# A change to a kernel

A Trainium2 kernel in raw Bass. Each change is traced through the code before it is run; then its result is given, and at the end why.

## The inputs

The reference program's inputs, by name, type and shape:

~~~text
x: float32 [384, 1024]
src: int32 [6528]
dst: int32 [6528]
edge_type_5: int32 [6528]
L0_gnn_edge_type_weights: float32 [4]
L0_gnn_wq: float32 [1024, 1024]
L0_gnn_bq: float32 [1024]
L0_gnn_wk: float32 [1024, 1024]
L0_gnn_bk: float32 [1024]
L0_gnn_wv: float32 [1024, 1024]
L0_gnn_bv: float32 [1024]
L0_gnn_wiq: float32 [1024, 1024]
L0_gnn_biq: float32 [1024]
L0_gnn_wik: float32 [1024, 1024]
L0_gnn_bik: float32 [1024]
L0_gnn_wiv: float32 [1024, 1024]
L0_gnn_biv: float32 [1024]
L0_gnn_wo: float32 [1024, 1024]
L0_gnn_bo: float32 [1024]
L0_ffn_clip_x: float32 [1]
L0_ffn_clip_down: float32 [1]
L0_ffn_w_gate: float32 [352, 1024]
L0_ffn_w_up: float32 [352, 1024]
L0_ffn_w_down: float32 [1024, 352]
~~~

## The kernel

This version passes the check below. Parts that the changes do not touch are left out, as marked.

~~~python
from contextlib import ExitStack
import concourse.bass as bass
from concourse import mybir
F32 = mybir.dt.float32
F32R = mybir.dt.float32r
BF16 = mybir.dt.bfloat16
F16 = mybir.dt.float16
I32 = mybir.dt.int32
I8 = mybir.dt.int8
ALU = mybir.AluOpType
ACT = mybir.ActivationFunctionType
X_AXIS = mybir.AxisListType.X
AXES = (X_AXIS, mybir.AxisListType.XY)
P = 128
N = 384
NT = N // P
C = 1024
KT = C // P
D = 64
HC = C // 2
E = 6528
EC = 56
GROUPS = 13
LISTS = 3
PER_LIST = E // P // LISTS
I_F = 352
I_TILES = [(0, P), (P, P), (2 * P, I_F - 2 * P)]
IT = len(I_TILES)
RING = 4
STAGE = 4
PIECES = [slice(q * C // 4, (q + 1) * C // 4) for q in range(4)]
CV, CIV, CQ, CK, CPAIR, CO = 0, 8, 16, 24, 32, 48
CHUNKS = 56
BACK = 31
AHEAD = 2
TURNED_BACK = (4, 5, 6, 7)
MAGIC = 1.5 * 2.0 ** 23
HALF = 1536.0
HALF_BITS = 0x6600
NO_EDGE = -1e30
LEAST_WEIGHT = 1e-30
QMAX = 127.0
LN_EPS = 1e-5
ROOT_C = 32.0
SCALE = 1.0 / D ** 0.5
BIAS_V, BIAS_Q, BIAS_K, BIAS_IQ, BIAS_IK, BIAS_IV = (KT * i for i in range(6))
def gnn_ffn(nc, x, weights, biases, bias_o, edge_cols, edge_rows, edge_w, clips,
            w_gate_up, w_down, codes, out):
    with ExitStack() as ctx:
        def sb(name, shape, dt):
            return ctx.enter_context(nc.sbuf_tensor(name, shape, dt))
        def sem(name):
            return ctx.enter_context(nc.semaphore(name))
        X = sb("X", [P, NT, C], F32)
        XT = [sb(f"XT{i}", [P, KT, N], F32R) for i in range(2)]
        AT = [sb(f"AT{i}", [P, KT, N], F32R) for i in range(2)]
        QT = [sb(f"QT{i}", [P, KT, N], F32R) for i in range(2)]
        V2 = sb("V2", [P, NT, C], F32)
        stage = sb("stage", [P, STAGE, C], F32)
        ring = [sb(f"ring{i}", [P, RING, C], F32R) for i in range(2)]
        scratch = sb("scratch", [P, 3 * NT * N], F32)
        PT = [[sb(f"PT{h}{i}", [P, NT, N], F32R) for i in range(2)] for h in range(2)]
        Q2 = [[sb(f"Q2{b}{i}", [P, N], F32R) for i in range(2)] for b in range(2)]
        K2 = [sb(f"K2{i}", [P, N], F32R) for i in range(2)]
        ROWS = [slice(h * D, h * D + D) for h in range(2)]
        VA = [sb(f"VA{h}", [P, NT, P], F32R) for h in range(2)]
        guT = sb("guT", [P, KT, 2 * I_F], BF16)
        wdN = sb("wdN", [P, KT, I_F], BF16)
        ident = sb("ident", [P, P], F32)
        wide = sb("wide", [P, 5 * P], BF16)
        tri = sb("tri", [P, P], BF16)
        place = sb("place", [P, EC], I32)
        last_stats = sb("last_stats", [P, 3, 6], F32)
        bounds = sb("bounds", [P, 4], F32)
        bias = sb("bias", [P, 6 * KT], F32)
        edges = sb("edges", [P, 3, EC], I32)
        erow = sb("erow", [2 * EC, P], I32)
        rows = sb("rows", [2 * EC, P], F16)
        sel = sb("sel", [2 * EC, EC], F16)
        later = sb("later", [P, 8, P], BF16)
        turner = sb("turner", [P, P], F16)
        minus = sb("minus", [P, 1], F32)
        eps = sb("eps", [P, 1], F32)
        unclip = sb("unclip", [P, 1], F32)
        scaled_inv = sb("scaled_inv", [P, NT], F32)
        fsc = sb("fsc", [P, 3, 2 * 4, 2], F32)
        ecol = sb("ecol", [P, 8, EC], F32)
        dup = sb("dup", [P, EC], F32)
        diag = sb("diag", [P, P], F32)
        ew = sb("ew", [P, 8, 4], F32)
        clip = sb("clip", [P, 4, 2], F32)
        stats = sb("stats", [P, NT, 2, 6], F32)
        mv = sb("mv", [P, NT, 2], F32)
        rs = sb("rs", [P, 7, NT], F32)
        sums = sb("sums", [P, 3], F32)
# ... lines 96 to 101 left out
        PS = ctx.enter_context(nc.psum_tensor("PS", [P, 8, HC], F32))
        PROJ, TPOSE, OUT = 0, 2, 1
        def score_bank(p, h, m):
            return 2 + h * NT + m if p < 7 else 2 + (2 * m + h) % 4
        def turn_bank(p, h, m):
            return 2 + h * NT + m if p < 7 else 2 + (h * NT + m) % 4
        INNER_V = ((7, 6, 5), (0, 1, 4))
        KEYS = 4
# ... lines 110 to 113 left out
        FFN_BUF = (2, 0, 1, 2, 0, 1, 0, 1)
        FFN_LANDED = (32, 32, 32, 48, 64, 64, 96, 80)
        SM = [scratch[:, h * NT * N:(h + 1) * NT * N].rearrange("p (t n) -> p t n", t=NT) for h in range(2)]
# ... lines 117 to 130 left out
        row_part = [V2[:, m, 0:HC] for m in range(NT)]
        blank = scratch[:, 3 * C:3 * C + N].rearrange("p (a n) -> p a n", a=1)
        tables = [scratch[:, 0:NT * N], scratch[:, NT * N:2 * NT * N],
                  PT[0][0][:, :, :].rearrange("p t n -> p (t n)").bitcast(F32)]
        mask_flat = scratch[:, 2 * NT * N:3 * NT * N]
        gu_ps = PS[:, 2, :].bitcast(F16).rearrange("p (k i) -> p k i", k=KT)
        DN_BANK = (6, 2, 0)
        wdT = stage[:, 2:4, :].rearrange("p s c -> p (s c)").bitcast(BF16)[:, 0:IT * C].rearrange("p (i c) -> p i c", i=IT)
        def dn_ps(i):
            return PS[:, DN_BANK[i], :].bitcast(BF16)
        WO, GATE, UP, DOWN, RED = ((0, 6), (7, 4), (5, (2, 4))), (2, 5, 1), (0, 7, 3), ((6, 2, 3, 4), (0, 5, 1, 7)), (5, 4)
        DIRECT, SPREAD = (5, 1, 7), 2
        ROW_PIECES = (slice(0, HC // 2), slice(HC // 2, HC))
        TURNED = ((1, 0, 7), (3, 6, 4))
        V_BANK = (7, 6, 0, 1, 0, 1, 0, 1)
        FIRST = (4, 5, 6, 0, 1, 2, 3, 7)
        def x_turned(k):
            return PS[:, k, 0:N].rearrange("p (m n) -> p m n", m=NT) if k < 7 else PS[:, 4:4 + NT, N:HC]
        xt_tile = [[XT[i][:, k, :].rearrange("p (m n) -> p m n", m=NT) for k in range(KT)] for i in range(2)]
        def wo_chunk(c):
            if c < RING:
                return [ring[i][:, c, :] for i in range(2)]
            area, at_c = (QT, (c - RING) * C) if c < 7 else (AT, 0)
            return [area[i][:, :, :].rearrange("p k n -> p (k n)")[:, at_c:at_c + C] for i in range(2)]
        def turned(hf, m):
            return PS[:, TURNED[hf][m], :].rearrange("p (k n) -> p k n", k=4)
# ... lines 157 to 160 left out
        x_in = [sem(f"x_in{i}") for i in range(NT)]
        edges_in = sem("edges_in")
        small_in = sem("small_in")
        bc_in = sem("bc_in")
        bo_added = sem("bo_added")
        consts = sem("consts")
        dve_chain = sem("dve_chain")
        act_chain = sem("act_chain")
        sums_in = sem("sums_in")
        var_ready = sem("var_ready")
        root_ready = sem("root_ready")
        y_ready = sem("y_ready")
        t_full = sem("t_full")
        t_high = sem("t_high")
        t_low = sem("t_low")
        proj_high = sem("proj_high")
        proj_low = sem("proj_low")
        acc_free = sem("acc_free")
        rows_ready = sem("rows_ready")
        cols_ready = sem("cols_ready")
        blank_ready = sem("blank_ready")
        kind_ready = sem("kind_ready")
        codes_blank = [sem(f"codes_blank{b}") for b in range(LISTS)]
        place_ready = sem("place_ready")
        scattered = [sem(f"scattered{b}") for b in range(LISTS)]
        code_back = [sem(f"code_back{b}") for b in range(LISTS)]
        pool_chain = sem("pool_chain")
        key_full = sem("key_full")
        key_used = sem("key_used")
        ffn_in = [sem(f"ffn_in{i}") for i in range(3)]
        iv_full = sem("iv_full")
# ... lines 192 to 240 left out
        class Chain:
            def __init__(self, eng, s):
                self.eng, self.sem, self.n = eng, s, 0
            def link(self, ins):
                ins.then_inc(self.sem, 1)
                self.n = self.n + 1
            def join(self):
                self.eng.wait_ge(self.sem, self.n)
            def step(self, ins):
                self.link(ins)
                self.join()
        block = ctx.enter_context(nc.Block())
        @block.sync
        def _(sp):
            def load(c, slot):
                sp.dma_start(stage[:, slot, :], weights[bass.ds(c, 1), :, :].rearrange("c p n -> p (c n)")
                             ).then_inc(stage_in[slot], 16)
            def load_ffn(s, taken):
                if taken:
                    sp.wait_ge(ffn_evac, taken)
                i, j = s // 4, s % 4
                buf = FFN_BUF[s]
                if j < IT:
                    sp.dma_start(gu_in[buf], w_gate_up[IT * i + j:IT * i + j + 1, :, :].rearrange(
                        "s p (b n) -> p (s b) n", b=2)).then_inc(ffn_in[buf], 16)
                sp.dma_start(dn_in[buf], w_down[s:s + 1, :, :].rearrange("s p n -> p (s n)")
                             ).then_inc(ffn_in[buf], 16)
            for t in range(NT):
                sp.dma_start(X[:, t, :], x[t * P:(t + 1) * P, :]).then_inc(x_in[t], 16)
            for c in range(STAGE):
                load(c, c)
            sp.wait_ge(blank_ready, 1)
            for b in range(LISTS):
                sp.dma_start(codes[b].rearrange("(m p n) -> p m n", m=NT, p=P), blank.to_broadcast([P, NT, N])
                             ).then_inc(codes_blank[b], 16)
            def chunks(first, last):
                with sp.Fori(first // STAGE, last // STAGE) as i:
                    for j in range(STAGE):
                        sp.wait_ge(w_low, STAGE * i + (j - STAGE + 1))
                        load(STAGE * i + j, j)
            def next_chunk(c):
                sp.wait_ge(w_low, c - STAGE + 1)
                load(c, c % STAGE)
# ... lines 284 to 311 left out
        def _(pool):
# ... lines 313 to 332 left out
            pool.affine_select(out=turner[:, :], in_=turner[:, :], compare_op=ALU.not_equal, fill=1.0,
                               base=0, pattern=[[-1, P]], channel_multiplier=1).then_inc(consts, 1)
            pool.memset(blank, 0.0).then_inc(blank_ready, 1)
            chain = Chain(pool, pool_chain)
            chain.step(pool.affine_select(out=sel[:, :], in_=sel[:, :], compare_op=ALU.not_equal, fill=float(N),
                                          base=0, pattern=[[-1, EC]], channel_multiplier=1))
            pool.affine_select(out=sel[:, :], in_=sel[:, :], compare_op=ALU.not_equal, fill=1.0,
                               base=-EC, pattern=[[-1, EC]], channel_multiplier=1).then_inc(rows_ready, 1)
            SRC, DST, KEY, TYP, NEG, VAL, SPARE = range(7)
# ... lines 342 to 344 left out
            chain.link(pool.tensor_copy(ecol[:, DST, :], edges[:, 1, :]))
            chain.step(pool.tensor_scalar(ecol[:, TYP, :], edges[:, 2, :], 4.0, -1.0, ALU.min, ALU.add))
            chain.link(pool.tensor_scalar(ecol[:, KEY, :], ecol[:, SRC, :], float(N), None, ALU.mult))
            chain.step(pool.tensor_scalar(ecol[:, NEG, :], ecol[:, TYP, :], 0.0, 4.0, ALU.is_lt, ALU.mult))
            chain.link(pool.tensor_tensor(ecol[:, KEY, :], ecol[:, KEY, :], ecol[:, DST, :], ALU.add))
            chain.step(pool.tensor_tensor(ecol[:, TYP, :], ecol[:, TYP, :], ecol[:, NEG, :], ALU.add))
            pool.sem_inc(cols_ready, 1)
            def edge_values():
                parts = (VAL, NEG, SPARE, SPARE + 1)
                pool.wait_ge(kind_ready, 1)
                for w, to in enumerate(parts):
                    chain.link(pool.tensor_scalar(ecol[:, to, :], ecol[:, TYP, :], float(w), ew[:, 5, w:w + 1],
                                                  ALU.is_equal, ALU.mult))
                chain.join()
                chain.link(pool.tensor_tensor(ecol[:, VAL, :], ecol[:, VAL, :], ecol[:, NEG, :], ALU.add))
                chain.step(pool.tensor_tensor(ecol[:, SPARE, :], ecol[:, SPARE, :], ecol[:, SPARE + 1, :], ALU.add))
                chain.step(pool.tensor_tensor(ecol[:, VAL, :], ecol[:, VAL, :], ecol[:, SPARE, :], ALU.add))
            def low(c, slot):
                pool.wait_ge(w_high, c + 1)
                for piece in PIECES:
                    ins = pool.tensor_tensor(ring[1][:, slot, piece], stage[:, slot % STAGE, piece],
                                             ring[0][:, slot, piece].bitcast(F32), ALU.subtract)
                ins.then_inc(w_low, 1)
            pool.wait_ge(y_ready, NT + 1)
            for c in range(CIV + 1):
                low(c, c % RING)
            edge_values()
            low(CIV + 1, (CIV + 1) % RING)
            pool.wait_ge(place_ready, 1)
            for i in range(PER_LIST):
                for b in range(LISTS):
                    t = b * PER_LIST + i
                    if i:
                        pool.wait_ge(scattered[b], 16 * i)
                    else:
                        pool.wait_ge(codes_blank[b], 16)
                    pool.indirect_dma_start(codes[b].rearrange("(n a) -> n a", a=1),
                                            bass.IndirectOffsetOnAxis(ap=place[:, t:t + 1], axis=0),
                                            ecol[:, VAL, t:t + 1], None, bounds_check=N * N - 1, oob_is_err=False
# ... lines 384 to 394 left out
            def spare_low(c):
                pool.wait_ge(w_high, c + 1)
                high, low_part = wo_chunk(c - CO)
                pool.tensor_tensor(low_part, stage[:, c % STAGE, :], high.bitcast(F32), ALU.subtract).then_inc(w_low, 1)
            def pair_v(u):
                for h, r in enumerate(ROWS):
                    if u:
                        pool.wait_ge(o_full, 2 * u + h - 1)
                    pool.tensor_copy(VA[h][:, :, r], V2[:, :, u * P + h * D:u * P + h * D + D]).then_inc(vp_high, 1)
                    pool.wait_ge(vp_high, 2 * u + h + 1)
                    pool.sem_inc(vp_seen, 1)
                    pool.tensor_tensor(VA[h][:, :, ROWS[1 - h]], V2[:, :, u * P + h * D:u * P + h * D + D],
                                       VA[h][:, :, r].bitcast(F32), ALU.subtract).then_inc(vp_low, 1)
            pair_v(0)
            for c in range(CPAIR + 4, 40):
# ... lines 410 to 421 left out
            for m in range(NT):
                pool.wait_ge(row_scaled, m + 1)
                for cs in ROW_PIECES:
                    pool.tensor_tensor(X[:, m, cs], row_part[m][:, cs], X[:, m, cs], ALU.add).then_inc(row_out, 1)
        @block.scalar
        def _(act):
            chain = Chain(act, act_chain)
            act.dma_start(edges[:, :, :], edge_cols).then_inc(edges_in, 16)
            act.dma_start(erow[:, :], edge_rows).then_inc(edges_in, 16)
            act.dma_start(bias[:, :], biases).then_inc(small_in, 16)
            act.dma_start(ew[:, 0, :], edge_w.rearrange("(a n) -> a n", a=1).to_broadcast([P, 4])
                          ).then_inc(small_in, 16)
# ... lines 434 to 437 left out
            def high(c2, c, slot):
                act.wait_ge(stage_in[slot % STAGE], 16 * (c2 + 1))
                act.wait_ge(w_used, c + 1)
                act.activation(ring[0][:, slot, :], stage[:, slot % STAGE, :], ACT.Copy).then_inc(w_high, 1)
            def spare_high(c):
                act.wait_ge(stage_in[c % STAGE], 16 * (c // STAGE + 1))
                act.wait_ge(w_used, RING + (CO if c == CHUNKS - 1 else CO - 1))
                act.activation(wo_chunk(c - CO)[0], stage[:, c % STAGE, :], ACT.Copy).then_inc(w_high, 1)
            def t_take(tau, bank, dst):
                act.wait_ge(t_full, tau + 1)
                act.activation(dst, PS[:, bank, 0:N], ACT.Copy).then_inc(t_high, 1)
            def root(var, m):
                act.activation(rs[:, 1, m:m + 1], var, ACT.Sqrt, scale=0.25, bias=eps[:, 0:1]).then_inc(root_ready, 1)
            act.wait_ge(var_ready, 1)
            root(mv[:, 0, 1:2], 0)
# ... lines 453 to 469 left out
            def early(dst, chunk0, bias0):
                with act.Fori(0, 2) as i:
                    for j in range(4):
                        high(i + ((chunk0 + AHEAD + j) // STAGE), 4 * i + (chunk0 + AHEAD + j), (j + AHEAD) % RING)
                        act.wait_ge(w_used, 4 * i + (RING + chunk0 + j + 1))
                        act.activation(dst[0][:, bass.ds(4 * i + j, 1), :].rearrange("p k n -> p (k n)"),
                                       PS[:, PROJ + j % 2, 0:N], ACT.Identity,
                                       bias=bias[:, bass.ds(4 * i + (bias0 + j), 1)]).then_inc(proj_high, 1)
            act.wait_ge(small_in, 3 * 16)
            def ffn_take(s):
                i, j = s // 4, s % 4
                act.wait_ge(ffn_q, s + 1)
                act.activation(wdN[:, s, :], dn_half[FFN_BUF[s]], ACT.Identity, bias=minus[:, 0:1]).then_inc(down_packed, 1)
                if j < IT:
                    i0, iw = I_TILES[j]
                    act.wait_ge(ffn_full, IT * i + j + 1)
                    act.activation(guT[:, :, I_F * i + i0:I_F * i + i0 + iw], gu_ps[:, :, 0:iw], ACT.Identity,
                                   bias=minus[:, 0:1]).then_inc(ffn_evac, 1)
            for s in range(8):
                high((s + AHEAD) // STAGE, s + AHEAD, (s + AHEAD) % RING)
                if s == 1:
                    chain.step(act.activation(ew[:, 1, :], ew[:, 0, :], ACT.Abs))
                    chain.step(act.activation(ew[:, 2, :], ew[:, 1, :], ACT.Exp, scale=-1.0))
                elif s == 2:
                    act.activation(ew[:, 3, :], ew[:, 2, :], ACT.Ln, bias=1.0).then_inc(soft_in, 1)
                elif s == 3:
                    act.activation(clip[:, 1, :], clip[:, 0, :], ACT.Exp, scale=-1.0).then_inc(soft_in, 1)
                elif s == 7:
                    ffn_take(0)
                act.wait_ge(w_used, RING + s + 1)
                act.activation(AT[0][:, s, :], PS[:, V_BANK[s], 0:N], ACT.Identity,
                               bias=bias[:, BIAS_V + s:BIAS_V + s + 1]).then_inc(proj_high, 1)
            for s in range(8):
                high((s + CIV + AHEAD) // STAGE, s + CIV + AHEAD, (s + AHEAD) % RING)
# ... lines 504 to 508 left out
                    for m in range(NT):
                        if m < NT - 1:
                            act.wait_ge(iv_full, 2 * (s // 4) + m + 1)
                        else:
                            act.wait_ge(w_used, RING + CIV + s + 1)
                        act.activation(V2[:, m, s // 4 * HC:(s // 4 + 1) * HC], PS[:, INNER_V[s // 4][m], :], ACT.Copy
                                       ).then_inc(acc_free, 1)
            early(QT, CQ, BIAS_Q)
            early(AT, CK, BIAS_K)
            def q_high(t):
                act.wait_ge(w_used, 2 * t + (RING + CPAIR + 1))
                act.activation(Q2[t % 2][0][:, :], PS[:, PROJ, 0:N], ACT.Identity,
                               bias=bias[:, BIAS_IQ + t:BIAS_IQ + t + 1]).then_inc(proj_high, 1)
            def k_high(t):
                act.wait_ge(w_used, 2 * t + (RING + CPAIR + 2))
                act.activation(K2[0][:, :], PS[:, PROJ + (t < 2), 0:N], ACT.Identity,
                               bias=bias[:, BIAS_IK + t:BIAS_IK + t + 1]).then_inc(proj_high, 1)
            def exps(p, h):
                act.wait_ge(greatest_in, 2 * p + h + 1)
                for m in range(NT):
                    ins = act.activation(SM[h][:, m, :], SM[h][:, m, :], ACT.Exp, scale=-1.0,
                                         bias=smx[:, 0, h * NT + m:h * NT + m + 1],
                                         accum_out=smx[:, 2, h * NT + m:h * NT + m + 1])
                ins.then_inc(exp_done, 1)
            def o_take(u, h):
                r = slice(h * D, h * D + D)
                act.wait_ge(o_full, 2 * u + h + 1)
                act.activation(XT[0][r, u, :], PS[r, OUT, 0:N], ACT.Identity,
                               bias=bias[r, BIAS_IV + u:BIAS_IV + u + 1]).then_inc(o_high, 1)
            def probs_high(u, h):
                for m in range(NT):
                    t_take(6 * u + (KT + h * NT + m), turn_bank(u, h, m), PT[h][0][:, m, :])
            def pair_high(c):
                high(c // STAGE, c, c % RING)
# ... lines 543 to 591 left out
            for m in range(NT):
# ... lines 593 to 597 left out
                if m < NT - 1:
                    act.wait_ge(mean_ready, m + 1)
                    act.activation(V2[:, m, :], X[:, m, :], ACT.Identity, bias=nmean[:, m:m + 1]).then_inc(centred, 1)
                    act.wait_ge(centred, m + 1)
                    act.wait_ge(inv_ready, m + 1)
# ... lines 603 to 619 left out
            def down_take(i):
                iw = I_TILES[i][1]
                act.wait_ge(down_full, i + 1)
                act.activation(wdT[0:iw, i, :], dn_ps(i)[0:iw, :], ACT.Copy).then_inc(down_ready, 1)
# ... lines 624 to 639 left out
        def _(pe):
            pe.sem_inc(w_used, RING)
            pe.wait_ge(consts, 11)
            def keep_clock(n, columns=slice(0, N), bank=0):
                for _ in range(n):
                    pe.matmul(PS[:, bank, columns], wide[:, 0:P], wide[:, 0:columns.stop - columns.start],
                              start=True, stop=True)
# ... lines 647 to 658 left out
            def passes(outs, lhs, rhs, start, stop):
                for n, (a, b) in enumerate(((0, 0), (0, 1), (1, 0))):
                    ins = pe.matmul(outs, lhs[a], rhs[b], start=start and n == 0, stop=stop and n == 2,
                                    skip_group_check=True)
                return ins
            def begin(c, a):
                pe.wait_ge(w_low, c + 1)
                if a is not None:
                    pe.wait_ge(proj_low, a + 1)
            def part(slot, bank, src, ks):
                w = [ring[i][:, slot, :].rearrange("p (k o) -> p k o", k=KT) for i in range(2)]
                for k in ks:
                    ins = passes(PS[:, PROJ + bank, 0:N], [w[i][:, k, :] for i in range(2)],
                                 [src[i][:, k, :] for i in range(2)], k == 0, k == KT - 1)
                return ins
            def finish(ins):
                ins.then_inc(w_used, 1)
            def project(c, a, slot, src):
                begin(c, a)
                finish(part(slot, slot % 2, src, range(KT)))
            def ffn_turn(s):
                if s % 4 == IT:
                    return
                n = IT * (s // 4) + s % 4
                pe.wait_ge(ffn_q, s + 1)
                if n:
                    pe.wait_ge(ffn_evac, n)
                buf, iw = FFN_BUF[s], I_TILES[s % 4][1]
                for k in range(KT):
                    ins = pe.transpose(gu_ps[:, k, 0:iw], gu_half[buf][0:iw, k // 4, k % 4 * P:(k % 4 + 1) * P],
                                       turner[0:iw, 0:iw])
                ins.then_inc(ffn_full, 1)
            def keys(g):
                if g > 1:
                    pe.wait_ge(key_used, g - 1)
                for n in range(4):
                    e = 4 * g + n
                    ins = pe.matmul(PS[:, KEYS + g % 2, n * P:(n + 1) * P],
                                    sel[:, e:e + 1].to_broadcast([2 * EC, P]), rows[:, :], start=True, stop=True,
                                    skip_group_check=True)
                ins.then_inc(key_full, 1)
# ... lines 700 to 703 left out
                def rest(n):
                    k = FIRST[n]
                    if s == 0:
                        pe.wait_ge(t_low, 2 + n + 1)
                    pe.matmul(outs, w[0][:, k, :], XT[1][:, k, :], start=False, stop=False, skip_group_check=True)
                def low_weight(n):
                    k = FIRST[n]
                    return pe.matmul(outs, w[1][:, k, :], XT[0][:, k, :], start=False, stop=n == KT - 1,
                                     skip_group_check=True)
# ... lines 713 to 740 left out
            for c in range(8):
                i, j = c // 4, c % 4
                pe.wait_ge(w_low, CIV + c + 1)
                if i == 0:
                    pe.wait_ge(proj_low, 2 * j + 4)
                w = [ring[s][:, c % RING, :].rearrange("p (k o) -> p k o", k=2) for s in range(2)]
                for m in range(NT):
                    if c == 0 and m == 2:
                        pe.wait_ge(key_used, 13)
                    if c == 4 and m == 0:
                        pe.wait_ge(proj_low, 8 + 2)
                    for k2 in range(2):
                        k = 2 * j + k2
# ... lines 754 to 756 left out
                        ins.then_inc(iv_full, 1)
                finish(ins)
                if c < 6:
                    ffn_turn(c + 2)
            pe.wait_ge(acc_free, NT + 1)
            project(CQ, 8, 0, XT)
            pe.wait_ge(acc_free, 2 * NT)
            for c in range(CQ + 1, CK):
                project(c, c - CQ + 8, c % RING, XT)
            with pe.Fori(0, 2) as i:
                for j in range(4):
                    project(4 * i + (CK + j), 4 * i + (16 + j), j, XT)
            def score(p, tiles):
                for m in tiles:
                    for n, (a, b) in enumerate(((0, 0), (0, 1), (1, 0))):
                        for h, r in enumerate(ROWS):
                            ins = pe.matmul(PS[:, score_bank(p, h, m), 0:N], Q2[p % 2][a][r, m * P:(m + 1) * P],
                                            K2[b][r, :], start=n == 0, stop=n == 2)
                            if n == 2:
                                ins.then_inc(s_full[h], 1)
            def turn_probs(u, h):
                pe.wait_ge(p_ready, 2 * u + h + 1)
                for m in range(NT):
                    if u == 7 and (h, m) > (1, 0):
                        pe.wait_ge(t_low, 2 + KT + 6 * u + m)
                    for n in range(NT):
                        ins = pe.transpose(PS[:, turn_bank(u, h, m), n * P:(n + 1) * P],
                                           SM[h][:, n, m * P:(m + 1) * P], ident[:, :])
                    ins.then_inc(t_full, 1)
            def weigh(u, h):
                pe.wait_ge(vp_low, 2 * u + h + 1)
                if u or h:
                    pe.wait_ge(o_low, 2 * u + h)
                pe.wait_ge(t_low, 2 + KT + 6 * u + NT * (h + 1))
                for m in range(NT):
                    for s in range(2):
                        ins = pe.matmul(PS[:, OUT, 0:N], VA[h][:, m, :], PT[h][s][:, m, :],
                                        start=(m, s) == (0, 0), stop=(m, s) == (NT - 1, 1))
                ins.then_inc(o_full, 1)
            def pair_part(c, ks, bank=0):
                return part(c % RING, bank, QT if c % 2 == 0 else AT, ks)
            def pair_project(c, bank=0):
                finish(pair_part(c, range(KT), bank))
            project(32, 24, 0, QT)
            project(33, 25, 1, AT)
            begin(34, 26)
            pair_part(34, range(0, 6))
            pe.wait_ge(proj_low, 2 + 26)
            score(0, range(NT))
            finish(pair_part(34, range(6, 8)))
            begin(35, 27)
            pair_project(35, 1)
            turn_probs(0, 0)
            turn_probs(0, 1)
            begin(36, 28)
            pair_project(36)
            pe.wait_ge(proj_low, 2 + 28)
            weigh(0, 0)
            for u in range(5):
                pe.wait_ge(proj_low, 2 + 2 * u + 28)
                pe.wait_ge(t_low, 2 + KT + 6 * u + 6)
                score(u + 1, range(NT))
                begin(37 + 2 * u, 2 * u + 30)
# ... lines 820 to 826 left out
            def output(m, hf, js):
                for j in js:
                    w = [chunk[:, :].rearrange("p (k o) -> p k o", k=2) for chunk in wo_chunk(4 * hf + j)]
                    if m == 0 or (m, hf) == (1, 0):
                        pe.wait_ge(w_low, CO + 4 * hf + j + 1)
                        pe.wait_ge(o_low, 4 * (j + 1))
                    for k2 in range(2):
                        k = 2 * j + k2
                        ins = passes(PS[:, WO[m][hf], :], [XT[i][:, k, m * P:(m + 1) * P] for i in range(2)],
                                     [w[i][:, k2, :] for i in range(2)], k == 0, k == KT - 1)
                    if j == 3:
                        ins.then_inc(wo_full, 1)
            pe.wait_ge(proj_low, 2 + 38)
            pe.wait_ge(t_low, 2 + KT + 6 * 6)
            score(6, range(NT))
# ... lines 842 to 845 left out
            turn_probs(6, 1)
            pe.wait_ge(proj_low, 2 + 40)
            output(0, 0, (0, 1))
            weigh(6, 0)
# ... lines 850 to 870 left out
            def output_last(g):
                if g:
                    pe.wait_ge(x_added, 4)
                cs = slice(g * HC // 2, (g + 1) * HC // 2)
                for j in range(4):
                    w = [chunk[:, :].rearrange("p (k o) -> p k o", k=2) for chunk in wo_chunk(4 + j)]
                    for k2 in range(2):
                        k = 2 * j + k2
                        ins = passes(PS[:, WO[2][1][g], cs], [XT[i][:, k, 2 * P:3 * P] for i in range(2)],
                                     [w[i][:, k2, cs] for i in range(2)], k == 0, k == KT - 1)
                ins.then_inc(wo_full, 1)
            def turn_y(m, hf):
                pe.wait_ge(y_scaled, m + 1 if m < NT - 1 else NT + hf)
                for k in range(4):
                    kc = 4 * hf + k
                    ins = pe.transpose(turned(hf, m)[:, k, :], V2[:, m, kc * P:(kc + 1) * P], ident[:, :])
                ins.then_inc(yt_full, 1)
            def spread_max(n, at_col, turns):
                pe.wait_ge(red_t, turns)
                pe.transpose(PS[:, RED[n], 0:P], gmx[:, at_col:at_col + 1].to_broadcast([P, P]), ident[:, :]
                             ).then_inc(red_b, 1)
# ... lines 892 to 909 left out
            def gate_up(g, i, ks, ms=slice(0, N)):
                i0, iw = I_TILES[i]
                for k in ks:
                    ins = pe.matmul(PS[0:iw, (GATE, UP)[g][i], ms], guT[:, k, g * I_F + i0:g * I_F + i0 + iw],
                                    xqT[:, k, ms], start=(k == 0 and ms.start == 0), stop=(k == KT - 1 and ms.stop == N),
                                    skip_group_check=True)
                return ins
# ... lines 917 to 957 left out
            def down_in(i):
                pe.wait_ge(down_ready, max(i + 1, 2))
                pe.wait_ge(hq_ready, i + 1)
            def direct(m, i):
                iw = I_TILES[i][1]
                ins = pe.matmul(PS[:, DIRECT[m], :], hq[0:iw, i, m * P:(m + 1) * P], wdT[0:iw, i, 0:HC],
                                start=(i == 0), stop=(i == IT - 1), skip_group_check=True)
                if i == IT - 1:
                    ins.then_inc(row_full, 1)
            def down(n):
                j = TURNED_BACK[n]
                for i, (_, iw) in enumerate(I_TILES):
                    ins = pe.matmul(PS[:, DOWN[0][n], 0:N], wdT[0:iw, i, j * P:(j + 1) * P], hq[0:iw, i, :],
                                    start=(i == 0), stop=(i == IT - 1), skip_group_check=True)
                ins.then_inc(d_full, 1)
            def turn_back(n):
                pe.wait_ge(d_scaled, n + 1)
                if n:
                    pe.wait_ge(row_scaled, n)
                for m in range(NT):
                    ins = pe.transpose(PS[:, DOWN[1][n], m * P:(m + 1) * P], down_t[n][:, m * P:(m + 1) * P], ident[:, :])
                ins.then_inc(back_full, 1)
# ... lines 980 to 991 left out
        def _(dve):
# ... lines 993 to 995 left out
            def root_first(var, m):
                chain.link(dve.tensor_scalar(rs[:, 0, m:m + 1], var, LN_EPS, 0.25, ALU.add, ALU.mult))
            def root_turn(n, m):
                dve.wait_ge(root_ready, n)
                chain.link(dve.reciprocal(rs[:, 4, m:m + 1], rs[:, 1, m:m + 1]))
            def root_next(m):
                chain.link(dve.scalar_tensor_tensor(rs[:, 3, m:m + 1], rs[:, 4, m:m + 1], rs[:, 0, m:m + 1],
                                                    rs[:, 1, m:m + 1], ALU.mult, ALU.add))
            def root_last(m):
                chain.link(dve.reciprocal(rs[:, 2, m:m + 1], rs[:, 3, m:m + 1]))
            def norm(m, cs=slice(0, C)):
                dve.tensor_scalar(V2[:, m, cs], X[:, m, cs], mv[:, m, 0:1], rs[:, 2, m:m + 1],
                                  ALU.subtract, ALU.mult).then_inc(y_ready, 1)
            dve.wait_ge(x_in[0], 16)
            for g in range(2):
# ... lines 1011 to 1046 left out
            def t_rest(tau, bank, high, low):
                dve.wait_ge(t_high, tau + 1)
                dve.tensor_tensor(low, PS[:, bank, 0:N], high.bitcast(F32), ALU.subtract).then_inc(t_low, 1)
            for n, k in enumerate(FIRST):
                dve.wait_ge(t_high, n + 1)
                dve.tensor_tensor(xt_tile[1][k], x_turned(k), xt_tile[0][k].bitcast(F32), ALU.subtract).then_inc(t_low, 1)
            SRC, DST, KEY, TYP, NEG, VAL = range(6)
            def tile_low(a, k, b, dst, col):
                dve.wait_ge(proj_high, a + 1)
                at_k = [dst[s][:, bass.ds(k, 1), :].rearrange("p k n -> p (k n)") for s in range(2)]
                dve.scalar_tensor_tensor(at_k[1], PS[:, PROJ + b, 0:N], bias[:, bass.ds(col, 1)],
                                         at_k[0].bitcast(F32), ALU.add, ALU.subtract).then_inc(proj_low, 1)
            dve.wait_ge(small_in, 3 * 16)
            def once(g):
                if g > 1:
                    dve.wait_ge(key_used, g - 1)
                dve.wait_ge(key_full, g + 1)
                for n in range(4):
                    e = 4 * g + n
                    ins = dve.scalar_tensor_tensor(later[:, g % 2 * 4 + n, :], PS[:, KEYS + g % 2, n * P:(n + 1) * P],
                                                   ecol[:, KEY, e:e + 1], tri[:, :], ALU.is_equal, ALU.mult,
                                                   accum_out=dup[:, e:e + 1])
                ins.then_inc(key_used, 1)
# ... lines 1070 to 1086 left out
            def low(c):
                dve.wait_ge(w_high, c + 1)
                dve.tensor_tensor(ring[1][:, c % RING, :], stage[:, c % STAGE, :], ring[0][:, c % RING, :].bitcast(F32),
                                  ALU.subtract).then_inc(w_low, 1)
            def kind_weights():
                dve.wait_ge(soft_in, 1)
                chain.step(dve.scalar_tensor_tensor(ew[:, 4, :], ew[:, 0, :], 0.0, ew[:, 3, :], ALU.max, ALU.add))
                dve.tensor_scalar(ew[:, 5, :], ew[:, 4, :], 1.0 / SCALE, LEAST_WEIGHT, ALU.mult, ALU.max
                                  ).then_inc(kind_ready, 1)
            for s in range(8):
# ... lines 1097 to 1100 left out
                if s == 6:
                    dve.wait_ge(key_used, GROUPS)
                    used = slice(0, LISTS * PER_LIST)
                    dve.scalar_tensor_tensor(place[:, used], dup[:, used], 2.0 ** 20, ecol[:, KEY, used], ALU.mult, ALU.add
                                             ).then_inc(place_ready, 1)
                if s == 5:
# ... lines 1107 to 1116 left out
            for s in range(8):
                low(CQ + 2 + s)
                if s < 2 * NT:
                    m, cs = s // 2, slice(s % 2 * HC, (s % 2 + 1) * HC)
                    dve.tensor_tensor(X[:, m, cs], X[:, m, cs], bo_bc[:, cs], ALU.add).then_inc(bo_added, 1)
                tile_low(s + 8, s, s % 2, QT, s + BIAS_Q)
            dve.wait_ge(soft_in, 2)
            chain.step(dve.tensor_scalar(clip[:, 2, :], clip[:, 1, :], 1.0, None, ALU.add))
            chain.step(dve.tensor_scalar(unclip[:, :], clip[:, 2, 0:1], QMAX, None, ALU.mult))
            chain.step(dve.reciprocal(clip[:, 3, :], clip[:, 2, :]))
            chain.step(dve.tensor_scalar(clip[:, 2, :], clip[:, 3, :], 1.0 / QMAX, None, ALU.mult))
            def k_tile(s):
                if CK + 2 + s < BACK:
                    low(CK + 2 + s)
                tile_low(s + 16, s, s % 2, AT, s + BIAS_K)
            def edge_base():
                for b in range(LISTS):
                    dve.wait_ge(codes_blank[b], 16)
                dve.wait_ge(kind_ready, 1)
                chain.link(dve.tensor_scalar(diag[:, :], ident[:, :], 0.0, NO_EDGE, ALU.is_equal, ALU.mult))
                chain.step(dve.memset(mask_flat, NO_EDGE))
                for m in range(NT):
                    chain.link(dve.scalar_tensor_tensor(mask[:, m, m * P:(m + 1) * P], ident[:, :], ew[:, 5, 3:4],
                                                        diag[:, :], ALU.mult, ALU.add))
                chain.join()
            def edges_over(b):
                dve.wait_ge(code_back[b], 16)
                chain.step(dve.copy_predicated(mask_flat, tables[b].bitcast(I32), tables[b]))
            for s in range(7):
                k_tile(s)
                if s == 1:
                    edge_base()
            edges_over(0)
            k_tile(7)
            edges_over(1)
            def q_low(t):
                dve.wait_ge(proj_high, 2 * t + 25)
                dve.scalar_tensor_tensor(Q2[t % 2][1][:, :], PS[:, PROJ, 0:N], bias[:, BIAS_IQ + t:BIAS_IQ + t + 1],
                                         Q2[t % 2][0][:, :].bitcast(F32), ALU.add, ALU.subtract).then_inc(proj_low, 1)
            def k_low(t):
                dve.wait_ge(proj_high, 2 * t + 26)
                dve.scalar_tensor_tensor(K2[1][:, :], PS[:, PROJ + (t < 2), 0:N], bias[:, BIAS_IK + t:BIAS_IK + t + 1],
                                         K2[0][:, :].bitcast(F32), ALU.add, ALU.subtract).then_inc(proj_low, 1)
            def masked(p, h, tiles):
                for m in tiles:
                    dve.wait_ge(s_full[h], NT * p + m + 1)
                    dve.sem_inc(s_seen, 1)
                    ins = dve.tensor_tensor_reduce(SM[h][:, m, :], PS[:, score_bank(p, h, m), 0:N], mask[:, m, :],
                                                   -SCALE, 3e38, ALU.add, ALU.min,
                                                   smx[:, 0, h * NT + m:h * NT + m + 1])
                    if (p, m) == (7, 0):
                        ins.then_inc(s_free, 1)
                    if m == NT - 1:
                        ins.then_inc(greatest_in, 1)
            def normalise(p, h):
                hs = slice(h * NT, (h + 1) * NT)
                dve.wait_ge(exp_done, 2 * p + h + 1)
                chain.step(dve.reciprocal(smx[:, 3, hs], smx[:, 2, hs]))
                for m in range(NT):
                    ins = dve.tensor_scalar(SM[h][:, m, :], SM[h][:, m, :], smx[:, 3, h * NT + m:h * NT + m + 1],
                                            None, ALU.mult)
                ins.then_inc(p_ready, 1)
            def o_rest(u, h):
                r = ROWS[h]
                dve.wait_ge(o_high, 2 * u + h + 1)
                chain.step(dve.scalar_tensor_tensor(XT[1][r, u, :], PS[r, OUT, 0:N], bias[r, BIAS_IV + u:BIAS_IV + u + 1],
                                                    XT[0][r, u, :].bitcast(F32), ALU.add, ALU.subtract))
                dve.tensor_tensor(XT[1][r, u, :], PS[ROWS[1 - h], OUT, 0:N], XT[1][r, u, :].bitcast(F32), ALU.add
                                  ).then_inc(o_low, 1)
            def probs_low(u, h):
                for m in range(NT):
                    t_rest(6 * u + (KT + h * NT + m), turn_bank(u, h, m), PT[h][0][:, m, :], PT[h][1][:, m, :])
# ... lines 1189 to 1224 left out
            def greatest(n):
                dve.wait_ge(red_b, n + 1)
                chain.step(dve.tensor_reduce(gmx[:, 9 + n:10 + n], PS[:, RED[n], 0:P], X_AXIS, ALU.max))
                return dve.reciprocal(gmx[:, 11 + n:12 + n], gmx[:, 9 + n:10 + n])
            most, least, over, under = (smx[:, c, :] for c in range(4))
            for m in range(NT):
# ... lines 1231 to 1238 left out
                for n, cs, acc in parts:
# ... lines 1240 to 1244 left out
                    dve.tensor_tensor_reduce(X[:, m, cs], acc, X[:, m, cs], 1.0, -3e38,
                                             ALU.add, ALU.max, to).then_inc(x_added, 1)
                    dve.wait_ge(x_added, t + 1)
                    chain.link(dve.bn_stats(last_stats[:, n, :] if m == NT - 1 else stats[:, m, n, :], X[:, m, cs]))
# ... lines 1249 to 1286 left out
            def last_y(hf):
                cs = slice(hf * HC, (hf + 1) * HC)
                dve.tensor_scalar(V2[:, NT - 1, cs], X[:, NT - 1, cs], mv[:, NT - 1, 0:1], scaled_inv[:, NT - 1:NT],
                                  ALU.subtract, ALU.mult).then_inc(y_scaled, 1)
            dve.wait_ge(inv_ready, NT)
            dve.wait_ge(y_scaled, NT - 1)
# ... lines 1293 to 1295 left out
            def widen(src, dst):
                return dve.tensor_copy(dst, src)
# ... lines 1298 to 1336 left out
            for n, j in enumerate(TURNED_BACK):
                cs = slice(j * P, (j + 1) * P)
                dve.wait_ge(back_full, n + 1)
                dve.tensor_tensor(X[:, :, cs], PS[:, DOWN[1][n], 0:N].rearrange("p (m n) -> p m n", m=NT), X[:, :, cs],
                                  ALU.add).then_inc(y_out, 1)
NAMES = ["x", "weights", "biases", "bias_o", "edge_cols", "edge_rows", "edge_w", "clips",
         "w_gate_up", "w_down"]
# ... lines 1344 to 1347 left out
    def tiles(w):
        return np.asarray(w).reshape(KT, P, KT, P).transpose(0, 3, 2, 1).reshape(KT, P, C)
    def halves(w):
        return np.asarray(w).reshape(2, HC, 4, 2, P).transpose(0, 2, 4, 3, 1).reshape(8, P, C)
# ... lines 1352 to 1370 left out
def kernel(**inputs):
# ... lines 1372 to 1376 left out
    args = [nc.dram_tensor(f"in_{n}", arrays[f"in_{n}"].shape, mybir.dt.from_np(arrays[f"in_{n}"].dtype),
                           kind="ExternalInput").ap() for n in NAMES]
    out = nc.dram_tensor("out", (N, C), F32, kind="ExternalOutput").ap()
    codes = [nc.dram_tensor(f"codes{b}", (N * N,), F32, kind="Internal").ap() for b in range(LISTS)]
# ... lines 1381 to 1384 left out
~~~

## The check

Each version is built for the chip and then run in the instruction-level simulator with its race detector on. The run must end, and the outputs must be finite and agree with the reference within bounds. A version can fail by a data race, a semaphore race, a deadlock, NaN or inf, wrong values, a read of memory that it has not written, or a refusal by the build. The simulator fills memory that was never written with NaN and refuses most reads of bytes that still belong to an earlier tile.

## Change 1, to the kernel above

~~~diff
--- before.py
+++ after.py
@@ -61,7 +61,7 @@
         scratch = sb("scratch", [P, 3 * NT * N], F32)
         PT = [[sb(f"PT{h}{i}", [P, NT, N], F32R) for i in range(2)] for h in range(2)]
         Q2 = [[sb(f"Q2{b}{i}", [P, N], F32R) for i in range(2)] for b in range(2)]
-        K2 = [sb(f"K2{i}", [P, N], F32R) for i in range(2)]
+        K2 = [[sb(f"K2{h}{i}", [P, N], F32R) for i in range(2)] for h in range(2)]
         ROWS = [slice(h * D, h * D + D) for h in range(2)]
         VA = [sb(f"VA{h}", [P, NT, P], F32R) for h in range(2)]
         guT = sb("guT", [P, KT, 2 * I_F], BF16)
@@ -173,6 +173,7 @@
         t_full = sem("t_full")
         t_high = sem("t_high")
         t_low = sem("t_low")
+        beside_zero = sem("beside_zero")
         proj_high = sem("proj_high")
         proj_low = sem("proj_low")
         acc_free = sem("acc_free")
@@ -365,6 +366,12 @@
                     ins = pool.tensor_tensor(ring[1][:, slot, piece], stage[:, slot % STAGE, piece],
                                              ring[0][:, slot, piece].bitcast(F32), ALU.subtract)
                 ins.then_inc(w_low, 1)
+            pool.wait_ge(blank_ready, 1)
+            for h in range(2):
+                for i in range(2):
+                    r = ROWS[1 - h]
+                    ins = pool.tensor_copy(K2[h][i][r, :], blank[r, 0, :])
+            ins.then_inc(beside_zero, 1)
             pool.wait_ge(y_ready, NT + 1)
             for c in range(CIV + 1):
                 low(c, c % RING)
@@ -521,8 +528,10 @@
                                bias=bias[:, BIAS_IQ + t:BIAS_IQ + t + 1]).then_inc(proj_high, 1)
             def k_high(t):
                 act.wait_ge(w_used, 2 * t + (RING + CPAIR + 2))
-                act.activation(K2[0][:, :], PS[:, PROJ + (t < 2), 0:N], ACT.Identity,
-                               bias=bias[:, BIAS_IK + t:BIAS_IK + t + 1]).then_inc(proj_high, 1)
+                for h, r in enumerate(ROWS):
+                    ins = act.activation(K2[h][0][r, :], PS[r, PROJ + (t < 2), 0:N], ACT.Identity,
+                                         bias=bias[r, BIAS_IK + t:BIAS_IK + t + 1])
+                ins.then_inc(proj_high, 1)
             def exps(p, h):
                 act.wait_ge(greatest_in, 2 * p + h + 1)
                 for m in range(NT):
@@ -769,9 +778,9 @@
             def score(p, tiles):
                 for m in tiles:
                     for n, (a, b) in enumerate(((0, 0), (0, 1), (1, 0))):
-                        for h, r in enumerate(ROWS):
-                            ins = pe.matmul(PS[:, score_bank(p, h, m), 0:N], Q2[p % 2][a][r, m * P:(m + 1) * P],
-                                            K2[b][r, :], start=n == 0, stop=n == 2)
+                        for h in range(2):
+                            ins = pe.matmul(PS[:, score_bank(p, h, m), 0:N], Q2[p % 2][a][:, m * P:(m + 1) * P],
+                                            K2[h][b][:, :], start=n == 0, stop=n == 2)
                             if n == 2:
                                 ins.then_inc(s_full[h], 1)
             def turn_probs(u, h):
@@ -801,6 +810,7 @@
             project(33, 25, 1, AT)
             begin(34, 26)
             pair_part(34, range(0, 6))
+            pe.wait_ge(beside_zero, 1)
             pe.wait_ge(proj_low, 2 + 26)
             score(0, range(NT))
             finish(pair_part(34, range(6, 8)))
@@ -1155,8 +1165,11 @@
                                          Q2[t % 2][0][:, :].bitcast(F32), ALU.add, ALU.subtract).then_inc(proj_low, 1)
             def k_low(t):
                 dve.wait_ge(proj_high, 2 * t + 26)
-                dve.scalar_tensor_tensor(K2[1][:, :], PS[:, PROJ + (t < 2), 0:N], bias[:, BIAS_IK + t:BIAS_IK + t + 1],
-                                         K2[0][:, :].bitcast(F32), ALU.add, ALU.subtract).then_inc(proj_low, 1)
+                for h, r in enumerate(ROWS):
+                    ins = dve.scalar_tensor_tensor(K2[h][1][r, :], PS[r, PROJ + (t < 2), 0:N],
+                                                   bias[r, BIAS_IK + t:BIAS_IK + t + 1],
+                                                   K2[h][0][r, :].bitcast(F32), ALU.add, ALU.subtract)
+                ins.then_inc(proj_low, 1)
             def masked(p, h, tiles):
                 for m in tiles:
                     dve.wait_ge(s_full[h], NT * p + m + 1)
~~~

### Trace

**Step 1. Hunks in order.**
- `K2` becomes `K2[h][i]`: four F32R tensors of [128, 384] instead of two.
- A new semaphore `beside_zero`.
- Pool: a wait on `blank_ready`, then four `tensor_copy` from `blank[r, 0, :]` into the rows of `K2[h][i]` outside head h; the last increments `beside_zero`.
- ACT `k_high`: two activations on 64 rows each; only the last increments `proj_high`. Banks 0 and 1.
- PE `score`: contraction over 128 rows of `Q2` and `K2[h][b]`, same score banks, same `s_full`.
- PE: `pe.wait_ge(beside_zero, 1)` before `score(0, ...)`.
- DVE `k_low`: two instructions on 64 rows each; the last increments `proj_low`.

**Step 2. Space.** Growth is 2 × 384 × 4 = 3072 bytes per partition. Old sum of the printed tensors:
- X 12288, XT/AT/QT 73728, V2 12288, stage 16384, ring 32768, scratch 13824, PT 18432, Q2 6144, K2 3072, VA 3072, guT 11264, wdN 5632. That is 208896.
- ident 512, wide 1280, tri 256, place 224, later 2048, ecol 1792, diag 512, erow 512, edges 672 and the other small ones bring it to 218472.

The Trainium skill gives 224 KiB active, 229376 bytes, and about 208 KiB (212992) after a 16 KiB descriptor scratch. The passing version's 218472 is already above 212992, so this build's carveout must be smaller than 16 KiB. The new sum is 221544, with 7832 bytes left below 229376, minus the few tensors in lines 96 to 101. The carveout's size would be set in the left-out part of `kernel`, so the total cannot be closed; it remains a risk, not a finding.

**Step 3. Are the zeros zero when copied?** `blank` is `scratch[:, 3072:3456]`, the last 384 columns of 3456, viewed as [P, 1, 384]; `blank[r, 0, :]` is [64, 384], matching `K2[h][i][r, :]`. The writer is `pool.memset(blank, 0.0).then_inc(blank_ready, 1)`. Pool waits for value 1 before copying, so even a same-engine read is gated on completion. SP waits on the same value and nothing printed clears it; two waiters on one increment are harmless.

**Step 4. Can `blank` be overwritten before the copies read it?** It lies inside `mask_flat` (columns 2304 to 3456). DVE's `edge_base` does `dve.memset(mask_flat, NO_EDGE)` after `codes_blank` and `kind_ready`, neither of which names the Pool copies. Is the memset ordered after them?
- Pool's copies precede `low(0, 0)`, whose last piece increments `w_low`.
- PE's `begin` and the inner-V loop wait on `w_low`, and `finish` increments `w_used`.
- ACT waits on `w_used` before raising `proj_high`; DVE's `tile_low` waits on `proj_high` many times before `s == 1` of the K loop.

Does Pool's later completion imply the copies' completion? The Trainium skill says each Q7 core takes its share of N+1 only after finishing its share of N, and an instruction completes only when all eight cores signal. Hence `low(0)` completing on all cores implies the copies are done on all of them. The read precedes the memset.

**Step 5. Does one increment cover four copies?** With h=0, r is rows 64–127 (cores 4–7); with h=1, rows 0–63 (cores 0–3). Cores 4–7 do no data work in the last copy, so could its increment fire while they still write `K2[0][1]`? The skill says idle cores also send a request and completion needs all eight; each core processes in FIFO order. A busy core's signal for the fourth copy follows its second. The increment covers all four. The copies write disjoint places and need no wait between them.

**Step 6. Is every K2 byte written before PE reads?** `K2[0][i]`: rows 0–63 by `k_high`/`k_low`, 64–127 by Pool. `K2[1][i]`: the reverse. PE waits `beside_zero >= 1` and `proj_low >= 28` before `score(0)`. In `k_low(0)`, `proj_high >= 26` precedes the DVE work, and its single increment keeps the total count unchanged: q and k still add one each. Later scores add no wait for the zeros, but PE passed it once and the zero rows have no later printed writer.

**Step 7. ACT pair.** For t=0: h=0 reads `PS[0:64, 1, 0:384]`, h=1 reads `PS[64:128, 1, 0:384]`; bias uses the same rows. ACT is strict FIFO, so the second's increment follows the first's completion. The trip t=2 uses bank 0, t=7 likewise, as `(t < 2)` is unchanged. DVE reads the bank only after `proj_high`, so ACT and DVE do not meet in a bank × quadrant here. Both halves write F32R, and bias and output start in the same quadrant.

**Step 8. DVE pair.** Each instruction has one PSUM tensor, one SBUF tensor and one SBUF pointer scalar, all starting at row 0 or all at row 64. There are not two SBUF tensor inputs, so the skill's hang form does not arise. Output `K2[h][1][r, :]` reads `K2[h][0][r, :]`, written by ACT under the waited value, and not the other DVE half. The second completes after the first in the in-order pipeline, so `proj_low` covers both before PE rewrites the bank.

**Step 9. Overwriting K2 while a score still reads it.** `k_high(1)` waits `w_used >= 2 + 4 + 32 + 2 = 40`, which PE reaches after `finish` of chunk 35, issued after `score(0)`. The skill states matmuls complete in program order, so score 0 has finished reading. For t=3 the wait is 44, chunk 39, after `score(2)` in the u loop by the same count; part of that loop is left out, but its schedule is untouched. `K2[h][1]` is rewritten later still, behind `proj_high`.

**Step 10. Values and banks.** Score h sums Q rows of head h times K, plus Q rows of the other head times zero. Q2 is full and finite on all 128 rows through `q_high`/`q_low`, so no NaN comes in. The three passes still pair (0,0), (0,1), (1,0) with `start` at n=0 in each bank; h=0 and h=1 use different banks: 2+m and 5+m for p<7, and (2m+h)%4+2 at p=7. For m=2, p=7, the banks repeat those of m=0, a reuse the left-out code gates on `s_free`; this change does not alter it. Operand shapes are [128,128] and [128,384], output 384 ≤ 512 columns.

**Step 11. Deadlock and stale names.** Pool's new wait depends only on its own memset; PE's on Pool work ahead of all weight splits. No cycle. All printed uses of `K2` are converted; an unseen use cannot be judged.

**Step 12. Forecast.** No fault was found in the printed lines. The riskiest new access is the Pool read of `blank`, later overwritten as `mask_flat`; it is closed by `ins.then_inc(w_low, 1)` through `w_used` and `proj_high`. The remaining doubt is the unseen carveout against 3072 more bytes. A pass is expected.

Verdict before the run: it passes the check (chance of passing: 82 in 100).

### Result

The version was refused by the build.

~~~text
AssertionError: ran out of SBUF while allocating tensor diag (dt.float32[128, 128]); need 512B, have 256B (base=229088, top=229344)
  line 1394, in kernel: gnn_ffn(nc, *args, codes, out)
  line 89, in gnn_ffn: diag = sb("diag", [P, P], F32)
  line 51, in sb: return ctx.enter_context(nc.sbuf_tensor(name, shape, dt))
~~~

## Trying a fix

The allocator stops at `diag`, which needs 512 bytes per partition between base 229088 and top 229344, where 256 remain. Four `K2` tensors of 384 × 4 bytes take 6144 instead of 3072. Without that growth the base would be 226016. `diag` is only the first victim, since `ew`, `clip`, `stats` and others follow. The line that sets it off is the new `K2 = [[sb(...)...]]`.

A repair must return all 3072 bytes. Tile 7 of `XT[0]` and `XT[1]` fits head 1: its last projection read is chunk 31, and `o_take(7, 0)` rewrites it only after PE has issued `weigh(7, 0)` behind every score. Zeros must then come after chunk 31, when `blank` is already mask. ACT can copy them from off-diagonal columns of `ident`, behind the last wait of `early(AT, ...)`, `w_used` 36.

~~~diff
--- before.py
+++ after.py
@@ -62,5 +62,5 @@
         PT = [[sb(f"PT{h}{i}", [P, NT, N], F32R) for i in range(2)] for h in range(2)]
         Q2 = [[sb(f"Q2{b}{i}", [P, N], F32R) for i in range(2)] for b in range(2)]
-        K2 = [[sb(f"K2{h}{i}", [P, N], F32R) for i in range(2)] for h in range(2)]
+        K2 = [[sb(f"K2{i}", [P, N], F32R) for i in range(2)], [XT[i][:, KT - 1, :] for i in range(2)]]
         ROWS = [slice(h * D, h * D + D) for h in range(2)]
         VA = [sb(f"VA{h}", [P, NT, P], F32R) for h in range(2)]
@@ -367,10 +367,4 @@
                                              ring[0][:, slot, piece].bitcast(F32), ALU.subtract)
                 ins.then_inc(w_low, 1)
-            pool.wait_ge(blank_ready, 1)
-            for h in range(2):
-                for i in range(2):
-                    r = ROWS[1 - h]
-                    ins = pool.tensor_copy(K2[h][i][r, :], blank[r, 0, :])
-            ins.then_inc(beside_zero, 1)
             pool.wait_ge(y_ready, NT + 1)
             for c in range(CIV + 1):
@@ -523,4 +517,9 @@
             early(QT, CQ, BIAS_Q)
             early(AT, CK, BIAS_K)
+            for h in range(2):
+                r = ROWS[1 - h]
+                for i in range(2):
+                    ins = act.activation(K2[h][i][r, :], ident[r, h * D:h * D + 1].to_broadcast([D, N]), ACT.Copy)
+            ins.then_inc(beside_zero, 1)
             def q_high(t):
                 act.wait_ge(w_used, 2 * t + (RING + CPAIR + 1))
~~~

The SBUF total returns to that of the passing version. Rows 64–127 of `ident` column 0 and rows 0–63 of column 64 are zero, and PE's wait on `beside_zero` still covers all four copies. The new risks are an unseen use of `XT` tile 7 during the pairs, the broadcast input on ACT, and one more semaphore. The printed waits order both ends of the tile's reuse, so a pass is likely. Chance of passing: 83 in 100.

The patched version passed the check.

The run confirms that the build fits and the reuse passes; the patched version was not run on a chip. It cures the fault. "A repair must return all 3072 bytes" claims more than is shown: `diag` lacked 256, and what the unseen tensors need is not printed. That `XT` tile 7 has no other use, and where `weigh(7, 0)` is called, rest on left-out lines. Given up are separate head 1 tensors and Pool's early zero copies, now in ACT's queue.

## Why change 1 failed

A raw kernel's tensors that stay open together must fit, with padding and reserve, below the allocator's top; the build tests each `sb(...)` in turn. Before the change, the 3328 bytes free at `diag` protected that line. The printed tensors ahead of it sum to 220608 bytes in the failing version, so 8480 bytes of its base are reserve and padding, a figure inferred from the message.

On a chip. The build refuses this version, so no program exists and nothing reaches a chip.

The trace in hindsight. Step 2 went wrong. Its sums, 218472 and 221544, recount correctly, but "with 7832 bytes left below 229376" measures against the whole partition, as if nothing were reserved. The step itself named an unseen carveout, and step 12 still forecast a pass. The overhead ahead of `diag` is 8480 bytes, more than those 7832. The printed code showed the danger: passing tensors of 218472 bytes leave at most 10904 for reserve, padding and further tensors, while the change takes 3072 of that. Knowledge of the allocator's reserve and padding would have settled it at `diag`, before the unseen declarations matter.

Step 5 is also false in its core map: rows 64–127 are not on cores 4–7. Cores are counted from the operand's start partition, so all four 64-row Pool copies run on cores 0–3. Its conclusion about the single increment survives, since each core takes its copies in order. The run of the patched version showed no second fault, but it no longer holds those Pool copies, so it does not test that step.

To carry over. When a change adds SBUF tensors to a nearly full raw kernel, add up the bytes at each later allocation and subtract the allocator's reserve and padding; a slack measured against the full 224 KiB does not show that it fits.
